# A change to a kernel

A Trainium2 kernel in raw Bass. Each change is traced through the code before it is run; then its result is given, and at the end why.

## The inputs

The reference program's inputs, by name, type and shape:

~~~text
x: float32 [6250, 96]
src: int32 [100000]
dst: int32 [100000]
edge_attr_4: float32 [100000, 4]
L0_gnn_W: float32 [96, 96]
L0_gnn_b: float32 [96]
L1_gnn_W_node: float32 [96, 96]
L1_gnn_b_node: float32 [96]
L1_gnn_g_node: float32 [96]
L1_gnn_beta_node: float32 [96]
L1_gnn_W_edge: float32 [4, 96]
L1_gnn_b_edge: float32 [96]
L1_gnn_g_edge: float32 [96]
L1_gnn_beta_edge: float32 [96]
L1_gnn_W_msg: float32 [288, 96]
L1_gnn_b_msg: float32 [96]
L1_gnn_g_msg: float32 [96]
L1_gnn_beta_msg: float32 [96]
L2_gnn_Wl1: float32 [96, 96]
L2_gnn_bl1: float32 [96]
L2_gnn_Wr1: float32 [96, 96]
L2_gnn_Wl2: float32 [96, 96]
L2_gnn_bl2: float32 [96]
L2_gnn_Wr2: float32 [96, 96]
L3_gnn_W1l: float32 [96, 96]
L3_gnn_b1: float32 [96]
L3_gnn_W1r: float32 [96, 96]
L3_gnn_W2l: float32 [96, 96]
L3_gnn_b2: float32 [96]
L3_gnn_W2r: float32 [96, 96]
~~~

## The kernel

This version passes the check below. Parts that the changes do not touch are left out, as marked.

~~~python
import math
from contextlib import ExitStack
import numpy as np
import concourse.bass as bass
from concourse import mybir
P = 128
F = 96
CH = 4
TE = CH * P
RING = 4
GT = 7
GC = GT * P
EDGE_DIM = 4
# ... lines 14 to 19 left out
PARTS = 3
AK = PARTS * PARTS * EDGE_DIM
SLOTS = 4
PACK = 4
REPEAT = 1024
NOW = 2
# ... lines 26 to 38 left out
def wait(eng, semaphore, value):
    if not (isinstance(value, int) and value <= 0):
        eng.wait_ge(semaphore, value)
# ... lines 42 to 48 left out
def build(nc, n_edges, x_in, chunk_last_in, node_rows_in, dst_cols_in, dst_before_in, dst_seq_in, src_cols_in, node_cols_in, next_row_in,
# ... lines 50 to 56 left out
    ET = edge_tiles(n_edges)
    EI = ET // RING
    EP = ET * TE
    NT = node_tiles(n_nodes)
    NG = NT // GT
# ... lines 62 to 68 left out
    EXT = joints(n_edges)
    KB = NT + EXT
    JOBS = EXT + NT
    assert n_nodes < NP and EXT == 2 and TE <= 2048 and JOBS == 51 and SLOTS == 4
    PARTS_F = PARTS * F
    PACKS = math.ceil(NT / PACK)
    SCATTERS = math.ceil(n_edges / P)
    EARLY = ET * NOW
    LATE = CN - EARLY
# ... lines 78 to 83 left out
    with ctx:
# ... lines 85 to 88 left out
        def sem(name):
            return ctx.enter_context(nc.semaphore(name))
        def ring_sems(name):
            return [sem(f"{name}{s}") for s in range(RING)]
        def sems(suffix, names):
            return {n: sem(f"{n}_{suffix}") for n in names.split()}
# ... lines 95 to 100 left out
        CELLS = JOBS * P * KB * P
        adj_all = dram("adj", [CELLS + (RING * NOW + LATE) * P, 1], f16)
        adj = adj_all[0:CELLS, :].rearrange("(t p c) a -> t p (c a)", p=P, c=KB * P)
        adj_halves = adj.rearrange("t p (h c) -> t p h c", h=2)
# ... lines 105 to 113 left out
        def node_rows(table, g):
            return table.rearrange("(k p) f -> p k f", p=P)[:, bass.ds(g * GT, GT), :]
# ... lines 116 to 133 left out
        def of_group(t, g):
            return t[:, bass.ds(g * GT, GT)]
        area = sb("area", [P, max(NT * 2 * F, 2 * RING * (TE + CH * F), SLOTS * KB * P // 2)])
        slots = area[:, 0:SLOTS * KB * P // 2].bitcast(f16).rearrange("p (s b n) -> p s b n", s=SLOTS, n=P)
# ... lines 138 to 140 left out
        assert 0 < FIRST_ENDS < NG and (NG - FIRST_ENDS) * GT * 2 * F <= RINGS_END
# ... lines 142 to 144 left out
        def parts_of(tensor):
            used = [0]
            def part(parts, width):
                used[0] += width
# ... lines 149 to 155 stand in the diff
        num_ring = ring(F, RING * TE)
        dst_rows = ring(P, RING * CH * F).rearrange("p (s c f) -> p s c f", s=RING, c=CH)
        out_ring = sb("out_ring", [P, RING, CH, 2 * F])
# ... lines 159 to 165 left out
        parts_of_y = [t[:, 0:KB * PARTS_F // 2].bitcast(bf16).rearrange("p (b c f) -> p b c f", c=PARTS, f=F)
# ... lines 167 to 188 left out
        split = parts_of(second)
        attr_f, attr_rest = split(P, EP * EDGE_DIM // P), split(P, EP * EDGE_DIM // P)
# ... lines 191 to 195 left out
        zeros = setup(P, KB * P // 4).bitcast(f16)
# ... lines 197 to 201 left out
        search_rows = [t.bitcast(i32).rearrange("p (k e) -> p k e", e=P) for t in (
            out_ring.rearrange("p s c f -> p (s c f)")[:, 0:HALF_GROUPS * GC],
            area[:, NT * 2 * F:NT * 2 * F + (NG - HALF_GROUPS) * GC])]
# ... lines 205 to 226 left out
        cell_late, is_late_repeat = late(P, LATE).bitcast(i32), late(P, LATE).bitcast(i32)
        copies_late = late(P, LATE // 2).bitcast(f16)
        tile_ready = sb("tile_ready", [1, NT], i32)
        group_stored = sb("group_stored", [1, NG], i32)
# ... lines 231 to 235 left out
        weigh = sb("weigh", [P, TE + (CH - 1) * P], bf16)
# ... lines 237 to 249 left out
        nd_sum, nd_sq = sb("nd_sum", [F, NG]), sb("nd_sq", [F, NG])
# ... lines 251 to 263 left out
        turned_in = sb("turned_in", [F + 1, 2, P])
        floor_of, above = sb("floor_of", [F, 2, P]), sb("above", [F, 2, P])
        spare = sb("spare", [P, 2])
        rest1, rest2 = sb("rest1", [P, F]), sb("rest2", [P, F])
# ... lines 268 to 273 stand in the diff
            return ps[0:parts, b, 0:width]
        def projected_pack(b):
            return ps[:, 4 + 2 * b:6 + 2 * b, :].rearrange("p b (k n) -> p (b k) n", n=2 * P)
        DECAY_BANK = 4
# ... lines 278 to 286 left out
        weights_landed, x_landed = sem("weights_landed"), sem("x_landed")
        cols_landed, seq_landed = sem("cols_landed"), sem("seq_landed")
        pool_step, consts_made = sem("pool_step"), sem("consts_made")
        dve_step = sem("dve_step")
        flag_made = sem("flag_made")
        attr_in_landed, w_split = sem("attr_in_landed"), sem("w_split")
        attr_cast, attr_left = sem("attr_cast"), sem("attr_left")
        soft_stored, later_stored = sem("soft_stored"), sem("later_stored")
        WEIGHTS = len(MATRICES) + len(BIAS) + CONVS + len(COLUMNS)
        SOFT_STORES, LATER_STORES = 3 + 2 * PARTS, 5 + CB + RING * LAST_ROUNDS
        ranks_summed, ranks_made = sem("ranks_summed"), sem("ranks_made")
        starts_made = sem("starts_made")
        lasts_landed, lasts_ready, lasts_summed, chunk_found = (
            sem("lasts_landed"), sem("lasts_ready"), sem("lasts_summed"),
            sem("chunk_found"))
        rows_landed = [sem(f"rows_landed{h}") for h in range(math.ceil(NG / 2))]
        summed_up_to, shifted, deg_made, prefix_summed = (
            sem("summed_up_to"), sem("shifted"), sem("deg_made"), sem("prefix_summed"))
        index_made, relu_made = sem("index_made"), sem("relu_made")
        coefs_made, ef_bias_summed = sem("coefs_made"), sem("ef_bias_summed")
        diags_made, rows_spread = sem("diags_made"), sem("rows_spread")
        idx_landed = sem("idx_landed")
        flags_landed, attr_landed, ranks_landed = [
            [sem(f"{name}{h}") for h in range(RING // 2)]
# ... lines 311 to 314 left out
        ends_landed = [sem(f"ends_landed{b}") for b in range(2)]
        first_ends_stored = sem("first_ends_stored")
        dst_stored = [sem(f"dst_stored{b}") for b in range(2)]
        var_summed, rooted = sem("var_summed"), sem("rooted")
        coef_var_made, coef_rooted = sem("coef_var_made"), sem("coef_rooted")
        EDGE = "turned summed back copied"
        edge = [sems(f"e{p}", EDGE + {SOFT: " hid hrelu squared maxed scored parted expd weighed wrapped",
                                      MESSAGE: " hid hrelu squared relued placed counted"}[kind])
                for p, kind in enumerate(PASSES)]
        node = [sems(f"n{p}", "copied mixed normed kept taken"
# ... lines 325 to 341 stand in the diff
        conv = sems("conv", "summed_up reduced extended posted turned evicted projected zkept split kept centred rooted"
                            " floored expd")
        def two_back(base, k):
            return base + (max(k - 1, 0) if isinstance(k, int) else k - 1)
        def pack_end(base, g):
# ... lines 347 to 352 stand in the diff
            lead(0, 0)
            for u in range(EI):
                for s in range(RING):
# ... lines 356 to 359 left out
        def two_before(step, u, s):
            if s >= 2:
                step(u, s - 2)
            elif not isinstance(u, int) or u:
                step(u - 1, RING + s - 2)
        def tile_before(step, u, s):
            if s:
                step(u, s - 1)
            elif not isinstance(u, int) or u:
                step(u - 1, RING - 1)
        def over_groups(eng, lead, lag, last=None, chain=None, steps=0, late=False):
# ... lines 371 to 375 left out
            with eng.Fori(1, NG - 1) as g:
# ... lines 377 to 385 left out
            if chain:
                chain.base, chain.n = start + steps * (NG - 1), 0
            lag(NG - 1)
            last(NG - 2)
            last(NG - 1)
# ... lines 391 to 425 left out
        def wait_for_ends(eng, p, g):
            if g >= 0:
                eng.wait_ge(ends_landed[g % 2], 16 * GT * (p * len(range(g % 2, NG, 2)) + g // 2 + 1))
# ... lines 429 to 431 left out
        def wait_for_tables(eng, p):
            if PASSES[p] == MESSAGE:
                eng.wait_ge(node[p - 1]["stored"], 16 * NG)
# ... lines 435 to 442 left out
        def _(sp):
# ... lines 444 to 446 left out
            sp.wait_ge(consts_made, 1)
# ... lines 448 to 462 left out
            for j in range(PARTS):
                rows = slice(j * PARTS * EDGE_DIM, (j + 1) * PARTS * EDGE_DIM)
                sp.dma_start(w_edge_parts[rows, :], w_part[j][rows, :]).then_inc(soft_stored, 16)
            sp.wait_ge(consts_made, 2)
# ... lines 467 to 482 left out
            def clear(tile, h):
                sp.dma_start(adj_halves[bass.ds(tile, 1), :, h, :].rearrange("a p c -> (a p) c"), zeros)\
                  .then_inc(adj_cleared, 16)
            for p, kind in enumerate(PASSES):
# ... lines 487 to 489 left out
                def load(u, h):
                    s = 2 * h
                    use, t, pair = p * EI + u, u * RING + s, u * (RING // 2) + h
                    one = bass.ds(pair, 1)
                    if kind == MESSAGE:
                        _, firsts = nc.values_load_multi_w_load_instructions(
                            first_rank[0:1, bass.ds(t * CH, 2 * CH)], engines=[mybir.EngineType.SP], min_val=0, max_val=NP,
                            skip_runtime_bounds_check_because="a count of runs, of which there are NP at most")
                    wait(sp, e["hid"], t + 2 - RING)
                    sp.dma_start(attr[:, s:s + 2, :].rearrange("p s e -> p (s e)"),
                                 attr_parts[:, bass.ds(t * TE, 2 * TE)].unsqueeze(0).to_broadcast([PARTS, PARTS * EDGE_DIM, 2 * TE]))\
# ... lines 501 to 510 left out
                    else:
# ... lines 512 to 514 left out
                        wait(sp, e["turned"], t + 2 - RING)
                        sp.dma_start(ranks[:, s:s + 2, :].rearrange("p s e -> p (s e)"),
                                     ranks_t[one, :].to_broadcast([P, 2 * TE])).then_inc(ranks_landed[h], 16)
                        for c in range(2 * CH):
# ... lines 519 to 525 stand in the diff
                    for tile in range(EI, JOBS):
                        clear(tile, 0)
                        clear(tile, 1)
                    for t in range(ET - RING * LAST_ROUNDS, ET):
                        sp.dma_start(soft_sums_t[t], zeros.bitcast(f32)[:, 0:CH * 2 * F]).then_inc(later_stored, 16)
                    sp.wait_ge(later_stored, 16 * LATER_STORES)
                    sp.wait_ge(deg_made, 1)
                    sp.dma_start(node_cols, node_cols_in).then_inc(cells_in_landed, 16)
# ... lines 534 to 539 left out
                if kind == SOFT:
# ... lines 541 to 546 left out
                    for g in range(NG):
# ... lines 548 to 554 left out
            sp.wait_ge(node[-1]["kept"], NG)
            def fill_first(j, lane, nth):
                if not (isinstance(j, int) and j < SLOTS):
                    sp.wait_ge(conv["summed_up"], j - (SLOTS - 1))
# ... lines 559 to 566 stand in the diff
                  .then_inc(joint_landed, 16)
            over_first_jobs(fill_first, sp, lambda: fill_joint(0))
            for i in range(1, EXT):
                fill_joint(i)
            sp.wait_ge(conv["summed_up"], NT - 1)
            sp.dma_start(links, adj[0:NT, :, NT * P:KB * P].rearrange("t p (e n) -> p t e n", e=EXT)).then_inc(links_landed, 16)
            for q in range(1, CONVS):
                def fill(j, lane, nth):
                    if isinstance(j, int) and j < SLOTS:
                        if q > 1:
                            sp.wait_ge(conv["summed_up"], jobs_in_front(q) - (JOBS - 1 - lane) % SLOTS)
                        elif lane < EXT:
                            sp.wait_ge(conv["summed_up"], NT - (NT - 1 - lane) % SLOTS)
# ... lines 580 to 583 left out
                    joint = isinstance(j, int) and j < EXT
                    at = NT + j if joint else j - EXT
                    width = NT if joint else KB
                    tile = adj[at, :, 0:width * P] if isinstance(at, int) else \
                        adj[bass.ds(at, 1), :, :].rearrange("a p c -> (a p) c")
                    sp.dma_start(slots[:, lane, 0:width, :].rearrange("p b n -> p (b n)"), tile).then_inc(slot_landed[lane], 16)
# ... lines 590 to 593 left out
        def _(pool):
            chain = Chain(pool, pool_step)
            nc.gpsimd.memset(x_sb[:, FULL:NT, :], 0.0).then_inc(consts_made, 1)
# ... lines 597 to 615 left out
                                    pattern=[[-1, P]], channel_multiplier=1)
            chain.do(nc.gpsimd.affine_select(out=tri_bf[:, :], in_=tri_bf[:, :], compare_op=ALU.is_ge, fill=0.0, base=0,
                                             pattern=[[1, P]], channel_multiplier=-1))
# ... lines 619 to 625 stand in the diff
            nc.gpsimd.affine_select(out=weigh[:, own_cols], in_=weigh[:, own_cols], compare_op=ALU.is_ge, fill=float(REPEAT),
                                    base=0, pattern=[[1, P]], channel_multiplier=-1)
            iota(iota_p[:, :], [[0, 1]], 1)
# ... lines 629 to 631 left out
            nc.gpsimd.iota(joint_block[:, :], pattern=[[1, EXT]], base=NT, channel_multiplier=0,
                           allow_small_or_imprecise_dtypes=True).then_inc(consts_made, 1)
            pool.wait_ge(chunk_found, 1)
            for k in range(NT):
                g = k // GT
                rows, at = (search_rows[0], k) if g < HALF_GROUPS else (search_rows[1], k - HALF_GROUPS * GT)
                pool.indirect_dma_start(out=rows[:, at, :], out_offset=None, in_=node_rows_in,
                                        in_offset=bass.IndirectOffsetOnAxis(ap=chunk_i[:, k:k + 1], axis=0))\
                    .then_inc(rows_landed[g // 2], 16)
            for p, kind in enumerate(PASSES):
# ... lines 642 to 644 left out
                else:
                    pool.wait_ge(node[p - 1]["stored"], 16 * NG)
                def gather_chunks(t, chunks):
                    s = t % RING
                    for c in chunks:
                        pool.indirect_dma_start(out=src_rows[:, s, c, :], out_offset=None, in_=gather_table[p],
                                                in_offset=bass.IndirectOffsetOnAxis(ap=src_cols[:, t * CH + c:t * CH + c + 1],
                                                                                    axis=0))\
# ... lines 653 to 656 left out
                def scatter_chunk(t, c):
                    s = t % RING
                    pool.indirect_dma_start(
                        out=adj_all, out_offset=bass.IndirectOffsetOnAxis(ap=cell_ring[:, s, c:c + 1], axis=0),
                        in_=copies_ring[:, s, c:c + 1], in_offset=None).then_inc(adj_made[s], 16)
                def scatter(t):
                    pool.wait_ge(redirected, t + 1)
                    for c in range(NOW):
                        scatter_chunk(t, c)
                def gather_and_scatter(t):
                    wait(pool, e["turned"], t - RING + 1)
                    for c in range(NOW):
                        gather_chunks(t, range(c * CH // NOW, (c + 1) * CH // NOW))
                        if c == 0:
                            pool.wait_ge(redirected, t - 3 + 1)
# ... lines 672 to 676 left out
                else:
                    pool.wait_ge(adj_cleared, 16 * 2 * JOBS)
                    for t in range(3):
                        gather(t)
                    for t in range(3, ET):
                        gather_and_scatter(t)
# ... lines 683 to 689 stand in the diff
                            in_=one_h[:, :], in_offset=None).then_inc(joint_ones_made, 16)
                def gather_ends(g):
                    if kind == SOFT:
                        rows, table = soft_ends(g), soft_sums_all
                    else:
                        rows, table = ends[:, g * GT:(g + 1) * GT, 0:F], sums_all
                    wait_for_ends(pool, p, g - 2)
                    for k in range(GT):
                        at = end_row[:, g * GT + k:g * GT + k + 1]
                        pool.indirect_dma_start(out=rows[:, k, :], out_offset=None, in_=table,
                                                in_offset=bass.IndirectOffsetOnAxis(ap=at, axis=0))\
# ... lines 701 to 708 left out
                for g in range(FIRST_ENDS if kind == SOFT else 0, NG):
                    gather_ends(g)
                if kind == MESSAGE:
                    pool.wait_ge(late_redirected, 2)
                    def batch_done(i):
                        begun = sum(min(BATCH, SCATTERS - EARLY - k * BATCH) for k in range(i % 2, i + 1, 2))
                        pool.wait_ge(late_made[i % 2], 16 * begun)
                        pool.sem_inc(adj_ready, 1)
                    for s in range(RING):
                        pool.wait_ge(adj_made[s], 16 * NOW * EI)
                    pool.wait_ge(joint_ones_made, 16 * EXT)
# ... lines 720 to 728 stand in the diff
                if kind == SOFT:
                    nc.gpsimd.iota(elsewhere_late[:, :], pattern=[[P, LATE]], base=CELLS + RING * NOW * P,
                                   channel_multiplier=1).then_inc(elsewhere_made, 1)
                    for g in range(NG):
                        pool.wait_ge(n["dst_kept"], g + 1)
                        wait_for_destinations(pool, g - 2)
                        for k in range(GT):
                            at = dst_row[:, g * GT + k:g * GT + k + 1]
                            pool.indirect_dma_start(out=dst_table, out_offset=bass.IndirectOffsetOnAxis(ap=at, axis=0),
                                                    in_=dst_bufs[g % DST_BUFS][:, k, :], in_offset=None)\
                                .then_inc(dst_stored[g % 2], 16)
        @block.tensor
        def _(pe):
            pe.wait_ge(consts_made, 2)
# ... lines 743 to 766 left out
            for p, kind in enumerate(PASSES):
# ... lines 768 to 872 left out
                if kind == SOFT:
                    turn_nodes(0)
                    mix(0)
                    for g in range(NG):
                        if g + 1 < NG:
# ... lines 878 to 880 left out
                        if g + 1 < NG:
# ... lines 882 to 884 left out
                    project_destinations(NG - 1)
                    pe.wait_ge(n["dst_kept"], NG)
                    pe.wait_ge(cells_made, 1)
# ... lines 888 to 898 left out
            def project_into(q, k, b):
                pe.wait_ge(conv["evicted"], k + (q * NT + 1))
                wait(pe, conv["split"], two_back(q * NT, k))
                wait(pe, conv["zkept"], two_back(q * NT, k))
                nc.tensor.matmul(bank(4 + b, P, 2 * F), turned_in[:, b, :], w_conv[q][:, :], start=True, stop=True)\
                  .then_inc(conv["projected"], 1)
            def turn_pack(q, g, source_of):
                wait(pe, conv["evicted"], two_packs_back(q * NT, g))
                for k in pack_tiles(g):
                    at = k % PACK * P
                    last = nc.tensor.transpose(bank(2 + g % 2, F)[:, at:at + P], source_of(k), ident[:, :])
# ... lines 910 to 916 stand in the diff
                    last = nc.tensor.matmul(projected_pack(g % 2)[:, k % PACK, 0:2 * F], turned_pack[:, g % 2, at:at + P],
                                            w_conv[q][:, :], start=True, stop=True)
                last.then_inc(conv["projected"], len(pack_tiles(g)))
            def wait_for_packs(q, s):
                whole_packs = (PACKS - 3) * PACK
                if s == 0:
                    pe.wait_ge(conv["split"], q * NT + whole_packs)
                elif s >= whole_packs and s % PACK == 0:
                    pe.wait_ge(conv["split"], q * NT + min(s + PACK, NT))
            for g in range(PACKS + 1):
                if g < PACKS:
                    pe.wait_ge(node[-1]["kept"], (pack_end(0, g) - 1) // GT + 1)
# ... lines 929 to 931 left out
            y = parts_of_y[0]
            def sum_up_first(j, lane, nth):
                pe.wait_ge(slot_landed[lane], nth * 16 + 16)
                wait(pe, conv["reduced"], j - 1)
# ... lines 936 to 941 stand in the diff
            def sum_up_joint(i):
                pe.wait_ge(conv["split"], NT)
                pe.wait_ge(conv["zkept"], NT)
# ... lines 945 to 954 left out
            def link_pack(g):
                wait(pe, conv["posted"], two_packs_back(0, g))
                for k in pack_tiles(g):
                    at = k % PACK * F
# ... lines 959 to 962 left out
                last.then_inc(linked, len(pack_tiles(g)))
            for g in range(PACKS + 2):
                if g < PACKS:
# ... lines 966 to 968 left out
                if 1 <= g <= PACKS:
                    pe.wait_ge(conv["posted"], pack_end(0, g - 1))
                    turn_pack(1, g - 1, lambda k: pack_out[:, k // PACK % 2, k % PACK, :])
            for q in range(1, CONVS):
                y = parts_of_y[q % 2]
                turn_at, project_at = (28, 38) if q % 2 else (12, 26)
                def sum_up(j, lane, nth):
                    joint = isinstance(j, int) and j < EXT
                    first = isinstance(j, int) and j == 0
                    b = (lane + q) % 2
                    uses = uses_of_slot(lane, q)
                    pe.wait_ge(slot_landed[lane], nth * 16 + 16 * (uses + 1))
                    wait(pe, conv["reduced"], j + (jobs_in_front(q) - 1))
                    if first and q > 1:
                        pe.wait_ge(conv["split"], (q + 1) * NT - 2)
                    follows = q > 1 and first or q < CONVS - 1 and not (isinstance(j, int) and j <= EXT)
                    to, k, side = (q, NT - 1, (NT - 1) % 2) if first else (q + 1, j - (EXT + 1), (lane + EXT + 1) % 2)
                    for s in range(NT if joint else KB):
                        if follows and s == turn_at:
                            pe.wait_ge(conv["posted"], k + ((to - 1) * NT + 1))
                            turn_into(to, k, side, layer_out[:, side, :])
                        if follows and s == project_at:
                            project_into(to, k, side)
                        if first and q == 1:
                            wait_for_packs(1, s)
                        if first and q > 1 and s >= NT - 2:
                            pe.wait_ge(conv["split"], q * NT + s + 1)
# ... lines 996 to 1003 left out
        def _(act):
            act.wait_ge(attr_in_landed, 32)
            for i, left in enumerate((attr_f, attr_rest, attr_rest)):
                wait(act, attr_left, i)
                nc.scalar.activation(attr_bf[i], left, ACT.Copy).then_inc(attr_cast, 1)
# ... lines 1009 to 1016 left out
            act.dma_start(next_row[:, :], next_row_in.to_broadcast([P, ET])).then_inc(cells_in_landed, 16)
            act.dma_start(next_cols[:, :], next_cols_in).then_inc(cells_in_landed, 16)
            act.wait_ge(consts_made, 2)
# ... lines 1020 to 1023 left out
            for p, kind in enumerate(PASSES):
# ... lines 1025 to 1043 left out
                def copy_back(u, s):
# ... lines 1045 to 1057 left out
                    else:
                        o = out_ring[:, s, 0:CH // 2, :].rearrange("p c f -> p (c f)")
                        nc.scalar.activation(o, bank(2 + s % 2, P, CH * F), ACT.Copy).then_inc(e["copied"], 1)
                        wait(act, e["copied"], t + 1)
                        act.dma_start(sums_t[bass.ds(t, 1), :, :].rearrange("a p n -> (a p) n"), o).then_inc(sums_stored[s], 16)
# ... lines 1063 to 1100 left out
                def keep(g):
                    act.wait_ge(n["normed"], g + 1)
                    nc.scalar.activation(of_group(x_sb, g), ng, ACT.Copy).then_inc(n["kept"], 1)
# ... lines 1104 to 1106 left out
                def copy_turned(g):
                    wait(act, n["mixed"], g)
                    act.wait_ge(n["turned"], g + 1)
                    nc.scalar.activation(fa[0:F, :], feature_major(0), ACT.Copy).then_inc(n["copied"], 1)
                def copy_result(g):
                    act.wait_ge(n["turned2"], g + 1)
                    nc.scalar.activation(node_feat[:, g * GC:(g + 1) * GC], feature_major(2), ACT.Copy).then_inc(n["copied2"], 1)
                def keep_sources(g):
                    act.wait_ge(n["src_made"], g + 1)
                    wait(act, n["stored"], g * 16)
                    nc.scalar.activation(xg, node_major(6)[:, 0:GT, 0:F], ACT.Copy).then_inc(n["src_kept"], 1)
                def keep_destinations(g):
                    act.wait_ge(n["dst_made"], g + 1)
                    wait_for_destinations(act, g - DST_BUFS)
                    nc.scalar.activation(dst_bufs[g % DST_BUFS], node_major(6)[:, 0:GT, 0:F], ACT.Copy).then_inc(n["dst_kept"], 1)
# ... lines 1122 to 1132 left out
                def norm_features(g):
                    wait(act, n["mixed"], g)
                    nc.scalar.activation(fx, node_feat[:, bass.ds(g * GC, GC)], ACT.Identity, bias=t_nd[:, :], scale=s_nd[:, :])\
                      .then_inc(n["copied"], 1)
                if kind == SOFT:
                    copy_turned(0)
                    for g in range(NG):
                        if g + 1 < NG:
# ... lines 1141 to 1147 left out
                    keep_destinations(NG - 1)
                else:
                    for g in range(NG):
# ... lines 1151 to 1154 left out
            def evict_into(q, k, b):
                act.wait_ge(conv["turned"], k + (q * NT + 1))
                wait(act, conv["projected"], two_back(q * NT, k))
                nc.scalar.activation(turned_in[0:F, b, :], bank(2 + b, F, P), ACT.Relu if q == 1 else ACT.Copy)\
                  .then_inc(conv["evicted"], 1)
            def keep_z(q, k, b):
                act.wait_ge(conv["split"], k + (q * NT + 1))
                nc.scalar.activation(z_sb[:, bass.ds(k, 1), :].rearrange("p a f -> p (a f)"), bank(4 + b, P, 2 * F)[:, F:2 * F],
                                     ACT.Copy).then_inc(conv["zkept"], 1)
            def evict_pack(q, g):
                act.wait_ge(conv["turned"], pack_end(q * NT, g))
                wait(act, conv["projected"], two_packs_back(q * NT, g))
                n = len(pack_tiles(g))
# ... lines 1168 to 1185 stand in the diff
                        return
                    k, b = j - EXT, (lane + EXT) % 2
                    if q % 2:
# ... lines 1189 to 1192 left out
                    if q == CONVS - 1:
                        if isinstance(k, int) and (k + 1) * P > n_nodes:
                            act.dma_start(out[k * P:n_nodes, :], layer_out[0:n_nodes - k * P, b, :]).then_inc(out_landed[b], 16)
                        else:
                            act.dma_start(out[bass.ds(k * P, P), :], layer_out[:, b, :]).then_inc(out_landed[b], 16)
                        return
                    if q == 1:
                        nc.scalar.activation(x_sb[:, bass.ds(k, 1), :].rearrange("p a f -> p (a f)"), layer_out[:, b, :], ACT.Copy)\
# ... lines 1201 to 1210 left out
        def _(dve):
# ... lines 1212 to 1222 left out
            dve.wait_ge(consts_made, 2)
# ... lines 1224 to 1232 left out
            chain.do(v.tensor_tensor(below[:, :], below[:, :], total[:, :], ALU.subtract))
# ... lines 1234 to 1237 left out
            v.tensor_tensor(attr_rest, attr_f, attr_bf[0], ALU.subtract).then_inc(attr_left, 1)
# ... lines 1239 to 1242 left out
            v.tensor_tensor(attr_rest, attr_rest, attr_bf[1], ALU.subtract).then_inc(attr_left, 1)
# ... lines 1244 to 1269 left out
            for g in range(NG):
                rows, at = (search_rows[0], g) if g < HALF_GROUPS else (search_rows[1], g - HALF_GROUPS)
                dve.wait_ge(rows_landed[g // 2], 16 * GT * min(2, NG - g // 2 * 2))
# ... lines 1273 to 1299 left out
            chain.do(v.tensor_tensor(end_j[:, :], end_j[:, :], end_row[:, :], ALU.bitwise_or))
            chain.do(v.tensor_scalar(end_i[:, :], end_i[:, :], 9, 9, ALU.logical_shift_right, ALU.logical_shift_left))
            chain.do(v.tensor_tensor(end_row[:, :], end_i[:, :], end_j[:, :], ALU.bitwise_or))
# ... lines 1303 to 1309 left out
            chain.do(v.tensor_tensor(below[:, :], below[:, :], total[:, :], ALU.subtract))
            chain.do(v.tensor_tensor(end_f[:, :], below[:, :], bank(3, P, NT), ALU.add))
            chain.do(v.tensor_tensor(end_f[:, :], end_f[:, :], has[:, :], ALU.subtract))
            chain.do(v.tensor_tensor(others[:, :], node_number[:, :], end_f[:, :], ALU.subtract))
            chain.do(v.tensor_scalar(others[:, :], others[:, :], all_with[:, :], None, ALU.add))
            chain.do(v.tensor_tensor(end_f[:, :], end_f[:, :], others[:, :], ALU.subtract))
# ... lines 1316 to 1320 left out
            dve.wait_ge(consts_made, 3)
            def cells_of_edges():
                dve.wait_ge(cells_in_landed, 16 * 3)
# ... lines 1324 to 1331 left out
                chain.do(v.tensor_tensor(by_tile(gap), spread(joint_row[:, :]), by_tile(w0), ALU.subtract))
# ... lines 1333 to 1340 left out
                chain.do(v.scalar_tensor_tensor(cell[:, :], node_cols, 7, low, ALU.logical_shift_left, ALU.bitwise_or))
                v.tensor_scalar(key[:, :], cell[:, :], 1 << 30, None, ALU.bitwise_or).then_inc(cells_made, 1)
                chain.do(v.tensor_scalar(joint_low[:, :], next_cols[:, :], P - 1, None, ALU.bitwise_and))
                chain.do(v.tensor_scalar(joint_tile[:, :], next_cols[:, :], 7, None, ALU.logical_shift_right))
                chain.do(v.scalar_tensor_tensor(joint_at[:, :], joint_tile[:, :], float(P), iota_p[:, :].to_broadcast([P, EXT]),
# ... lines 1346 to 1352 stand in the diff
                    whole_blocks = n if (b + n) * P <= CN else n - 1
                    chain.do(v.tensor_copy(key_rows[:, b:b + whole_blocks, :].rearrange("p b n -> p (b n)"),
                                           ps[:, 6 + b // 4, 0:whole_blocks * P]))
# ... lines 1356 to 1358 left out
            def norm_coefs(number, total, squares, count, g, beta, s, t):
                chain.do(v.reduce_sum(mu[:, :], total, axis=X))
                chain.do(v.reduce_sum(var[:, :], squares, axis=X))
                chain.do(v.tensor_scalar(mu[:, :], mu[:, :], 1.0 / count, None, ALU.mult))
                chain.do(v.tensor_tensor(tmp[:, :], mu[:, :], mu[:, :], ALU.mult))
                chain.do(v.scalar_tensor_tensor(var[:, :], var[:, :], 1.0 / count, tmp[:, :], ALU.mult, ALU.subtract))
# ... lines 1365 to 1369 left out
                chain.do(v.tensor_tensor(t[:, :], beta[:, :], tmp[:, :], ALU.subtract))
            for p, kind in enumerate(PASSES):
                e, n = edge[p], node[p]
                if kind == MESSAGE:
                    dve.wait_ge(edge[0]["squared"], ET)
                    norm_coefs(1, ef_sum[:, :], ef_sq[:, :], n_edges, col["g_edge"], col["beta_edge"], s_ef, t_ef)
# ... lines 1376 to 1379 left out
                    v.tensor_copy(weigh_words, weigh[:, :].bitcast(f32)).then_inc(constants_kept, 1)
# ... lines 1381 to 1399 left out
                def count_copies(u, s):
# ... lines 1401 to 1403 left out
                    for c in range(CH):
                        around = weigh_ps[:, (CH - 1 - c) * P:(CH - 1 - c) * P + TE]
                        last = v.scalar_tensor_tensor(same[:, c, :], keys[:, s, :], key[:, bass.ds(t * CH + c, 1)].bitcast(f32),
# ... lines 1407 to 1409 left out
                def redirect(u, s):
# ... lines 1411 to 1415 left out
                    v.tensor_scalar(cell_ring[:, s, :], cell[:, bass.ds(t * NOW, NOW)], 0, None, ALU.bitwise_or)\
                     .then_inc(marked, 1)
                    dve.wait_ge(marked, t + 1)
                    v.tensor_scalar(copies_ring[:, s, :], counted, float(REPEAT), None, ALU.min)
                    v.copy_predicated(cell_ring[:, s, :], is_repeat[:, s, :], elsewhere[:, s, :])\
                     .then_inc(redirected, 1)
# ... lines 1422 to 1461 left out
                elif kind == MESSAGE:
# ... lines 1463 to 1470 left out
                    v.copy_predicated(cell_late, is_late_repeat, elsewhere_late).then_inc(late_redirected, 1)
                if kind == MESSAGE:
# ... lines 1473 to 1481 left out
                    dve.wait_ge(n["nh_squared"], NG)
# ... lines 1483 to 1491 left out
                def layer_norm(g):
# ... lines 1493 to 1496 left out
                    v.reduce_sum(rstd[:, :], sq, axis=X).then_inc(var_summed, 1)
# ... lines 1498 to 1536 left out
            def split(source, y, done, count):
                first, second_part, third = [y[:, c, :] for c in range(PARTS)]
                chain.do(v.tensor_copy(first, source))
                chain.do(v.tensor_tensor(rest1[:, :], source, first, ALU.subtract))
                chain.do(v.tensor_copy(second_part, rest1[:, :]))
                chain.do(v.tensor_tensor(rest2[:, :], rest1[:, :], second_part, ALU.subtract))
                v.tensor_copy(third, rest2[:, :]).then_inc(done, 1)
                dve.wait_ge(done, count)
            def split_into(q, k, b):
                dve.wait_ge(conv["projected"], k + (q * NT + 1))
                split(bank(4 + b, P, F), parts_of_y[q % 2][:, bass.ds(k, 1), :, :].rearrange("p a c f -> p (a c) f"),
                      conv["split"], k + (q * NT + 1))
            def split_pack(q, g):
                dve.wait_ge(conv["projected"], pack_end(q * NT, g))
                n = len(pack_tiles(g))
                source, (left1, left2) = projected_pack(g % 2)[:, 0:n, 0:F], [r[:, 0:n, :] for r in (pack_rest1, pack_rest2)]
                first, second_part, third = [parts_of_y[q % 2][:, g * PACK:g * PACK + n, c, :] for c in range(PARTS)]
                chain.do(v.tensor_copy(first, source))
                chain.do(v.tensor_tensor(left1, source, first, ALU.subtract))
                chain.do(v.tensor_copy(second_part, left1))
                chain.do(v.tensor_tensor(left2, left1, second_part, ALU.subtract))
                v.tensor_copy(third, left2).then_inc(conv["split"], n)
                dve.wait_ge(conv["split"], pack_end(q * NT, g))
            for g in range(PACKS):
                split_pack(0, g)
            def reduce_job(j, lane, b):
                dve.wait_ge(conv["summed_up"], j + 1)
                v.tensor_reduce(whole[:, b, :], bank(lane % 2, P, PARTS_F).rearrange("p (c f) -> p f c", f=F), axis=X,
                                op=ALU.add).then_inc(conv["reduced"], 1)
                dve.wait_ge(conv["reduced"], j + 1)
            z_of = lambda k: z_sb[:, bass.ds(k, 1), :].rearrange("p a f -> p (a f)")
            def hold(j, lane, nth):
                b = lane % 2
                reduce_job(j, lane, b)
                v.scalar_tensor_tensor(z_of(j), whole[:, b, :], rdeg[:, bass.ds(j, 1)], z_of(j), ALU.mult, ALU.add)\
                 .then_inc(held, 1)
            dve.wait_ge(conv["zkept"], NT)
            def extend(i):
                dve.wait_ge(linked, i + 1)
                dve.wait_ge(held, NT if i else SLOTS + 1 + FIRST_ROUNDS * SLOTS)
                chain.do(v.tensor_reduce(whole[:, i % 2, :], bank(6 + i, P, PARTS_F).rearrange("p (c f) -> p f c", f=F), axis=X,
                                         op=ALU.add))
                split(whole[:, i % 2, :], parts_of_y[0][:, NT + i, :, :], conv["extended"], i + 1)
# ... lines 1580 to 1583 left out
            def post_pack(g):
                dve.wait_ge(linked, pack_end(EXT, g))
                wait(dve, conv["turned"], two_packs_back(NT, g))
                n = len(pack_tiles(g))
                tiles, result = slice(g * PACK, g * PACK + n), pack_out[:, g % 2, 0:n, :]
# ... lines 1589 to 1599 stand in the diff
                    acc = bank((lane + q) % 2, P, PARTS_F).rearrange("p (c f) -> p f c", f=F)
                    dve.wait_ge(conv["summed_up"], j + (jobs_in_front(q) + 1))
                    v.tensor_reduce(whole[:, b, :], acc, axis=X, op=ALU.add).then_inc(conv["reduced"], 1)
                    dve.wait_ge(conv["reduced"], j + (jobs_in_front(q) + 1))
                    if isinstance(j, int) and j < EXT:
                        split(whole[:, b, :], parts_of_y[q % 2][:, NT + j, :, :], conv["extended"], q * EXT + j + 1)
                        return
                    k = j - EXT
                    flat = lambda t: t[:, bass.ds(k, 1), :].rearrange("p a f -> p (a f)")
# ... lines 1609 to 1612 left out
                    if q == CONVS - 1:
                        if isinstance(k, int) and k < 2:
                            dve.wait_ge(conv["turned"], (q + 1) * NT)
                        else:
                            dve.wait_ge(out_landed[b], nth * 32 - (16 if b == lane else 0))
                    to = layer_out[:, b, :] if not q % 2 else mixed_in[:, b, :]
                    joining = v.scalar_tensor_tensor(to, whole[:, b, :], rdeg[:, bass.ds(k, 1)], flat(z_sb), ALU.mult, ALU.add)
                    if q % 2:
# ... lines 1621 to 1627 left out
                        v.tensor_scalar(layer_out[:, b, :], mixed_in[:, b, :], centre[:, b, 0:1], root_of[:, b:b + 1],
                                        ALU.subtract, ALU.mult).then_inc(conv["posted"], 1)
# ... lines 1630 to 1633 left out
                    if q == 2:
# ... lines 1635 to 1638 left out
                        wait(dve, conv["projected"], two_back((q + 1) * NT, k))
# ... lines 1640 to 1644 left out
def kernel(**inputs):
# ... lines 1646 to 1648 left out
    n_edges, ep = a["src"].shape[0], edge_tiles(a["src"].shape[0]) * TE
    def padded(v, fill):
        return np.concatenate([v, np.full((ep - n_edges,), fill, v.dtype)])
    w_msg = a["L1_gnn_W_msg"]
    matrices = [a["L0_gnn_W"], a["L1_gnn_W_node"], w_msg[0:F], w_msg[F:2 * F], w_msg[2 * F:3 * F]]
    rows = [a["L0_gnn_b"]]
# ... lines 1655 to 1690 left out
~~~

## The check

Each version is built for the chip and then run in the instruction-level simulator with its race detector on. The run must end, and the outputs must be finite and agree with the reference within bounds. A version can fail by a data race, a semaphore race, a deadlock, NaN or inf, wrong values, a read of memory that it has not written, or a refusal by the build. The simulator fills memory that was never written with NaN and refuses most reads of bytes that still belong to an earlier tile.

## Change 1, to the kernel above

~~~diff
--- before.py
+++ after.py
@@ -149,7 +149,7 @@
                 assert used[0] <= tensor.shape[1], (used[0], tensor.shape)
                 return tensor[0:parts, used[0] - width:used[0]]
             return part
-        HALF_GROUPS = NG // 2
+        HALF_GROUPS, HALF_BLOCKS = NG // 2, NT // 2
         ring = parts_of(area)
         src_rows = ring(P, RING * CH * F).rearrange("p (s c f) -> p s c f", s=RING, c=CH)
         sum_ring = ring(F, RING * TE)
@@ -268,6 +268,7 @@
         packed = late
         pack_rest1, pack_rest2 = [packed(P, PACK * F).rearrange("p (k f) -> p k f", f=F) for _ in range(2)]
         pack_out = packed(P, 2 * PACK * F).rearrange("p (b k f) -> p b k f", b=2, f=F)
+        pack_left1 = [pack_rest1, weigh[:, 0:2 * PACK * F].bitcast(f32).rearrange("p (k f) -> p k f", f=F)]
         turned_pack = hidden[0:F + 1, NT * F:NT * F + 2 * PACK * P].rearrange("p (b n) -> p b n", b=2)
         ps = ctx.enter_context(nc.psum_tensor("ps", [P, 8, 512], f32))
         def bank(b, parts=P, width=512):
@@ -325,17 +326,19 @@
                      + {SOFT: " prepared turned turned2 copied2 src_made src_kept dst_made dst_kept stored",
                         MESSAGE: " nh_made nh_kept nh_squared"}[kind])
                 for p, kind in enumerate(PASSES)]
-        cells_in_landed, cells_made, joint_cells_made = sem("cells_in_landed"), sem("cells_made"), sem("joint_cells_made")
+        cells_in_landed, cells_made = sem("cells_in_landed"), sem("cells_made")
         keys_turned, keys_kept, keys_stored = sem("keys_turned"), sem("keys_kept"), sem("keys_stored")
         keys_landed = [sem(f"keys_landed{h}") for h in range(RING // 2)]
-        zeros_made, adj_cleared, marked, redirected, joint_ones_made = (
-            sem("zeros_made"), sem("adj_cleared"), sem("marked"), sem("redirected"), sem("joint_ones_made"))
+        adj_cleared, marked, redirected, joint_ones_made = (
+            sem("adj_cleared"), sem("marked"), sem("redirected"), sem("joint_ones_made"))
         adj_made = [sem(f"adj_made{s}") for s in range(RING)]
         constants_kept = sem("constants_kept")
         late_redirected = sem("late_redirected")
         late_made, adj_ready = [sem(f"late_made{b}") for b in range(2)], sem("adj_ready")
         joint_landed, links_landed, linked = sem("joint_landed"), sem("links_landed"), sem("linked")
         held = sem("held")
+        last_half_landed = sem("last_half_landed")
+        part_cast, part_left = sem("part_cast"), sem("part_left")
         elsewhere_made = sem("elsewhere_made")
         slot_landed = [sem(f"slot_landed{s}") for s in range(SLOTS)]
         out_landed = [sem(f"out_landed{b}") for b in range(2)]
@@ -347,6 +350,14 @@
             return base + min((g + 1) * PACK, NT)
         def two_packs_back(base, g):
             return base + max(g - 1, 0) * PACK
+        def first_cast(g):
+            return 2 * g + 1
+        def second_cast(g):
+            return 2 * g + 2
+        def first_left(g):
+            return max(2 * g, 1)
+        def second_left(g):
+            return min(2 * g + 3, 2 * PACKS)
         def pack_tiles(g):
             return range(g * PACK, min((g + 1) * PACK, NT))
         def over_tiles(eng, lead, lag=None):
@@ -519,7 +530,7 @@
                             sp.dma_start(dst_rows[:, s + c // CH, c % CH, :], dst_table[bass.ds(firsts[c], P), :])\
                               .then_inc(window_landed[s + c // CH], 16)
                 if kind == SOFT:
-                    sp.wait_ge(zeros_made, 1)
+                    sp.wait_ge(consts_made, 3)
                 for h in range(RING // 2):
                     load(0, h)
                 if kind == SOFT:
@@ -559,8 +570,12 @@
                 batches = nc.values_load(tile_ready[0:1, bass.ds(j, 1)], engines=[mybir.EngineType.SP], min_val=1,
                                          max_val=BATCHES + 1)
                 sp.wait_ge(adj_ready, batches)
-                sp.dma_start(slots[:, lane, 0:NT, :].rearrange("p b n -> p (b n)"),
-                             adj[bass.ds(j, 1), :, 0:NT * P].rearrange("a p c -> (a p) c")).then_inc(slot_landed[lane], 16)
+                to = HALF_BLOCKS if isinstance(j, int) and j == NT - 1 else NT
+                sp.dma_start(slots[:, lane, 0:to, :].rearrange("p b n -> p (b n)"),
+                             adj[bass.ds(j, 1), :, 0:to * P].rearrange("a p c -> (a p) c")).then_inc(slot_landed[lane], 16)
+                if to < NT:
+                    sp.dma_start(slots[:, lane, to:NT, :].rearrange("p b n -> p (b n)"), adj[j, :, to * P:NT * P])\
+                      .then_inc(last_half_landed, 16)
             def fill_joint(i):
                 sp.wait_ge(adj_ready, ROWS_DONE[i])
                 sp.dma_start(joint_slots[:, i, :, :].rearrange("p b n -> p (b n)"), adj[NT + i, :, 0:NT * P])\
@@ -619,7 +634,7 @@
             nc.gpsimd.affine_select(out=shift, in_=shift, compare_op=ALU.not_equal, fill=1.0, base=1 - P,
                                     pattern=[[-1, P]], channel_multiplier=1)
             nc.gpsimd.memset(tri_bf[0:1, :], 0.0).then_inc(consts_made, 1)
-            nc.gpsimd.memset(zeros, 0.0).then_inc(zeros_made, 1)
+            nc.gpsimd.memset(zeros, 0.0)
             nc.gpsimd.memset(one_h[:, :], 1.0)
             nc.gpsimd.memset(weigh[:, early_cols], float(REPEAT))
             chain.do(nc.gpsimd.memset(weigh[:, CH * P - P:], 1.0))
@@ -683,7 +698,7 @@
                     for t in range(ET - 3, ET - 1):
                         scatter(t)
                     scatter(ET - 1)
-                    pool.wait_ge(joint_cells_made, 1)
+                    pool.wait_ge(cells_made, 2)
                     for i in range(EXT):
                         pool.indirect_dma_start(
                             out=adj_all, out_offset=bass.IndirectOffsetOnAxis(ap=joint_cell[:, i:i + 1], axis=0),
@@ -720,9 +735,10 @@
                     pool.sem_inc(adj_ready, 1)
                     for i in range(BATCHES):
                         for c in range(i * BATCH, min((i + 1) * BATCH, SCATTERS - EARLY)):
+                            rows = min(P, n_edges - (EARLY + c) * P)
                             pool.indirect_dma_start(
-                                out=adj_all, out_offset=bass.IndirectOffsetOnAxis(ap=cell_late[:, c:c + 1], axis=0),
-                                in_=copies_late[:, c:c + 1], in_offset=None).then_inc(late_made[i % 2], 16)
+                                out=adj_all, out_offset=bass.IndirectOffsetOnAxis(ap=cell_late[0:rows, c:c + 1], axis=0),
+                                in_=copies_late[0:rows, c:c + 1], in_offset=None).then_inc(late_made[i % 2], 16)
                         if i:
                             batch_done(i - 1)
                     batch_done(BATCHES - 1)
@@ -910,7 +926,10 @@
                 last.then_inc(conv["turned"], len(pack_tiles(g)))
             def project_pack(q, g):
                 pe.wait_ge(conv["evicted"], pack_end(q * NT, g))
-                wait(pe, conv["split"], two_packs_back(q * NT, g))
+                if q == 0:
+                    wait(pe, conv["split"], two_packs_back(q * NT, g))
+                elif g >= 2:
+                    pe.wait_ge(part_left, first_left(g - 2))
                 wait(pe, conv["zkept"], two_packs_back(q * NT, g))
                 for k in pack_tiles(g):
                     at = k % PACK * P
@@ -936,6 +955,8 @@
                 for s in range(NT):
                     if isinstance(j, int) and j == 0:
                         wait_for_packs(0, s)
+                    if isinstance(j, int) and j == NT - 1 and s == HALF_BLOCKS:
+                        pe.wait_ge(last_half_landed, 16)
                     last = nc.tensor.matmul(bank(lane % 2, P, PARTS_F), slots[:, lane, s, :],
                                             y[:, s, :, :].rearrange("p c f -> p (c f)"), start=s == 0, stop=s == NT - 1)
                 last.then_inc(conv["summed_up"], 1)
@@ -1168,18 +1189,39 @@
                 nc.scalar.activation(turned_pack[0:F, g % 2, 0:n * P], bank(2 + g % 2, F, n * P),
                                      ACT.Relu if q == 1 else ACT.Copy).then_inc(conv["evicted"], n)
             def keep_z_pack(q, g):
-                act.wait_ge(conv["split"], pack_end(q * NT, g))
+                if q == 0:
+                    act.wait_ge(conv["split"], pack_end(0, g))
                 n = len(pack_tiles(g))
                 nc.scalar.activation(z_sb[:, g * PACK:g * PACK + n, :], projected_pack(g % 2)[:, 0:n, F:2 * F], ACT.Copy)\
                   .then_inc(conv["zkept"], n)
-            def evict_and_keep_packs(q):
-                for g in range(PACKS):
-                    evict_pack(q, g)
-                    if g:
-                        keep_z_pack(q, g - 1)
-                keep_z_pack(q, PACKS - 1)
-            evict_and_keep_packs(0)
-            evict_and_keep_packs(1)
+            for g in range(PACKS):
+                evict_pack(0, g)
+                if g:
+                    keep_z_pack(0, g - 1)
+            keep_z_pack(0, PACKS - 1)
+            def y_part(g, c):
+                return parts_of_y[1][:, g * PACK:g * PACK + len(pack_tiles(g)), c, :]
+            def cast_first(g):
+                act.wait_ge(conv["projected"], pack_end(NT, g))
+                n = len(pack_tiles(g))
+                nc.scalar.activation(y_part(g, 0), projected_pack(g % 2)[:, 0:n, 0:F], ACT.Copy).then_inc(part_cast, 1)
+            def cast_second(g):
+                act.wait_ge(part_left, first_left(g))
+                nc.scalar.activation(y_part(g, 1), pack_left1[g % 2][:, 0:len(pack_tiles(g)), :], ACT.Copy).then_inc(part_cast, 1)
+            def cast_third(g):
+                act.wait_ge(part_left, second_left(g))
+                n = len(pack_tiles(g))
+                nc.scalar.activation(y_part(g, 2), pack_rest2[:, 0:n, :], ACT.Copy).then_inc(conv["split"], n)
+            for i in range(PACKS + 2):
+                if i < PACKS:
+                    evict_pack(1, i)
+                if 1 <= i <= PACKS:
+                    cast_second(i - 1)
+                if i >= 2:
+                    cast_third(i - 2)
+                if i < PACKS:
+                    cast_first(i)
+                    keep_z_pack(1, i)
             for q in range(1, CONVS):
                 def follow(j, lane, nth):
                     if isinstance(j, int) and j < EXT:
@@ -1346,7 +1388,7 @@
                                                 ALU.mult, ALU.add))
                 chain.do(v.scalar_tensor_tensor(joint_tile[:, :], joint_at[:, :], float(KB), joint_block[:, :], ALU.mult, ALU.add))
                 v.scalar_tensor_tensor(joint_cell[:, :], joint_tile[:, :], 7, joint_low[:, :], ALU.logical_shift_left,
-                                       ALU.bitwise_or).then_inc(joint_cells_made, 1)
+                                       ALU.bitwise_or).then_inc(cells_made, 1)
                 dve.wait_ge(keys_turned, 1)
                 for b in range(0, CB, 4):
                     n = min(4, CB - b)
@@ -1589,11 +1631,27 @@
                 chain.do(v.tensor_tensor(result, bank(g % 2, P, n * F).rearrange("p (k f) -> p k f", f=F),
                                          rdeg[:, tiles].unsqueeze(2).to_broadcast([P, n, F]), ALU.mult))
                 v.tensor_tensor(result, result, z_sb[:, tiles, :], ALU.add).then_inc(conv["posted"], n)
+            def leave_first(g):
+                dve.wait_ge(part_cast, first_cast(g))
+                dve.wait_ge(conv["zkept"], pack_end(NT, g))
+                n = len(pack_tiles(g))
+                v.tensor_tensor(pack_left1[g % 2][:, 0:n, :], projected_pack(g % 2)[:, 0:n, 0:F],
+                                parts_of_y[1][:, g * PACK:g * PACK + n, 0, :], ALU.subtract).then_inc(part_left, 1)
+            def leave_second(g):
+                dve.wait_ge(part_cast, second_cast(g))
+                if g:
+                    dve.wait_ge(conv["split"], pack_end(NT, g - 1))
+                n = len(pack_tiles(g))
+                v.tensor_tensor(pack_rest2[:, 0:n, :], pack_left1[g % 2][:, 0:n, :],
+                                parts_of_y[1][:, g * PACK:g * PACK + n, 1, :], ALU.subtract).then_inc(part_left, 1)
             post_pack(0)
-            for g in range(PACKS):
-                if g + 1 < PACKS:
-                    post_pack(g + 1)
-                split_pack(1, g)
+            for i in range(PACKS + 2):
+                if i + 1 < PACKS:
+                    post_pack(i + 1)
+                if 1 <= i <= PACKS:
+                    leave_first(i - 1)
+                if i >= 2:
+                    leave_second(i - 2)
             for q in range(1, CONVS):
                 def finish(j, lane, nth):
                     b = lane % 2
~~~

### Trace

1. Hunks in order:
 - `HALF_BLOCKS = NT // 2`. JOBS = 51 and EXT = 2 give NT = 49, NG = 7, PACKS = 13 (pack 12 has one tile), HALF_BLOCKS = 24.
 - `pack_left1`: `pack_rest1`, plus a float32 view of `weigh`.
 - Semaphores: `joint_cells_made` and `zeros_made` go; `last_half_landed`, `part_cast`, `part_left` come; four count helpers are added.
 - SP waits `consts_made` 3 instead of `zeros_made` 1.
 - `fill_first` splits the load of job 48 into blocks 0..23 and 24..48.
 - Pool: the `zeros` memset loses its increment; the joint scatter waits `cells_made` 2; late scatters use `[0:rows]`.
 - PE: `project_pack` has new waits for q = 1; `sum_up_first` waits for the last half.
 - ACT: q = 1 casts into `parts_of_y[1]`, with a new order against `keep_z_pack`.
 - DVE: `joint_cell` increments `cells_made`; `split_pack(1, g)` becomes `leave_first` and `leave_second`.

2. View of `weigh`. It has TE + 3·128 = 896 bf16 columns. The slice takes 2·4·96 = 768, which is 384 float32 = PACK·F, so it fits and is aligned. Is `weigh` still needed? The printed reader is `v.tensor_copy(weigh_words, weigh[:, :].bitcast(f32))` on DVE in the MESSAGE pass; counting then uses `weigh_ps`. The new writer is DVE, long after that pass. Some lines around `weigh` are left out, but no printed reader remains in the conv part.

3. `zeros`. Does `consts_made` 3 cover the memset? Pool increments `consts_made` at the x_sb memset, the tri_bf memset and the `joint_block` iota, all from one queue. `memset(zeros)` precedes `chain.do(nc.gpsimd.memset(weigh[:, CH * P - P:], 1.0))` and the iota. The Trainium skill's GPSIMD page says a core starts instruction N+1 only after finishing its share of N, and that completion needs all eight cores. The iota covers all partitions, so its increment follows every core's share of the memset. That page's stale-read warning concerns a Pool reader with no semaphore; here SP waits on one. No printed Pool wait between the memset and the iota depends on SP. Closed.

4. `cells_made`. The `key` write gives 1 and the later `joint_cell` write gives 2, both on DVE's queue. PE's `wait_ge(cells_made, 1)` can be met first only by the `key` write; Pool's wait for 2 needs both. Closed.

5. Late rows. `rows = min(P, n_edges - (EARLY + c) * P)`, c ending at SCATTERS - EARLY - 1. With SCATTERS = ceil(n_edges / P), the last rows value lies between 1 and 128, and earlier ones are 128. Offset and source are sliced alike. Does an omitted row matter? Only padding past n_edges is dropped, and cells never scattered hold the zeros from `clear`. `late_made` still rises by 16 per DMA, so `batch_done` counts are unchanged.

6. Job 48. With SLOTS = 4 its lane is 0. `slot_landed[0]` still gets one 16 for it; the second half uses its own semaphore, waited at s = 24 before `slots[:, lane, 24, :]` is read. Is job 48 a Python int on both sides? `over_first_jobs` is left out, but `held` is waited at SLOTS + 1 + FIRST_ROUNDS·SLOTS for all but the last stage, which fits a head of SLOTS + 1 jobs, and 49 = 5 + 4·10 + 4 leaves a tail with job 48 in it. SP and PE test the same condition. The destination blocks were used by job 44, covered by `summed_up` ≥ 45. Reuse by q = 1, lane 0: `NT - (NT-1-0) % 4` = 49, so all of job 48 is over. Closed.

7. `part_left` counts. DVE trips: i = 1 leave_first(0) → 1; i = 2 leave_first(1) → 2, leave_second(0) → 3; i = 3 leave_first(2) → 4, leave_second(1) → 5; i = 7 leave_first(6) → 12, leave_second(5) → 13; i = 13 → 24, 25; i = 14 leave_second(12) → 26. `first_left(6)` = 12, `second_left(5)` = 13, `second_left(12)` = min(27, 26) = 26. Correct.

8. `part_cast` counts. ACT: i = 0 cast_first(0) → 1; i = 1 cast_second(0) → 2, cast_first(1) → 3; i = 12 cast_second(11) → 24, cast_first(12) → 25; i = 13 cast_second(12) → 26. `first_cast(g)` = 2g+1 and `second_cast(g)` = 2g+2 agree.

9. Deadlock? In ACT trip i, `evict_pack(1, i)` needs turn(i), hence `posted` for pack i, made in DVE trip i-1 (post_pack(0) before the loop). cast_second(i-1) needs leave_first(i-1), DVE trip i, behind post_pack(i+1). That needs link(i+1), which needs `posted` of pack i-1 and PE past turn(i-1); leave_first(i-1) needs cast_first and keep_z of i-1 from ACT trip i-1. cast_third(i-2) needs leave_second(i-2), which needs cast_second(i-2) and cast_third(i-3), both in ACT trip i-1. cast_first(i) needs project(i): evicted(i) of this trip, `first_left(i-2)` and keep_z(i-2). PE's exact order of link, project and turn is left out, but PACKS + 2 trips leave project(g-2) in trip g; the link(i+2) ahead of it needs `posted` of pack i only. No cycle. On ACT and DVE the last trips 13 and 14 run only cast and leave steps, with counts present.

10. PSUM banks 4..7. The Trainium skill's PSUM page makes two readers in one bank and quadrant collide. cast_first(g) and keep_z(g) are both ACT; leave_first(g) waits `part_cast` and `zkept` up to pack_end(NT, g), so DVE reads after both. PE overwrites the pair in project(g+2) only after `first_left(g)` and zkept of pack g. For g = 0 and 1, pair readers from q = 0 and `extend` precede `linked`, `posted` and `turned`. Pack 12's pair is reused by `project_into(2, ...)`, which waits for `split` 98. Closed.

11. SBUF hazards. leave_second(g) reads DVE's own `pack_left1`; its wait for `second_cast(g)` follows cast_second, which waited for `first_left(g)`, so the read is fenced despite the Vector page's stale-read warning. leave_first(g) overwrites `pack_left1[g % 2]` after `first_cast(g)`; before that, cast_second(g-2) ran, and cast_third(g-2) waited for leave_second(g-2). `pack_rest2` is overwritten after `split` at pack_end(NT, g-1), incremented by its reader. keep_z(1, i) overwrites `z_sb` after post_pack(i) read it, through posted, turned, evicted, projected.

12. `split` now changes incrementing engine. DVE brings it to 49; ACT waited `split` 49 in `keep_z_pack(0, 12)` before its first cast. ACT brings it to 98. DVE's q = 2 increments follow PE work that waited for the q = 1 split, so the increments do not mix. The q = 1 sum reads all three parts; cast_third of a pack follows the other two on ACT.

13. Operands. ACT reads PSUM or SBUF float32 and writes bf16 to SBUF. `leave_first` takes one PSUM and one SBUF input; `leave_second` takes two SBUF inputs, which are full-height tiles as far as printed. The arithmetic is the same three-part split: cast, remainder, cast, remainder, cast. DVE's `finish` still sees `z_sb`, since leave_first(12) waited for zkept of 98.

14. No fault was found. The riskiest access is DVE's read of the projected banks beside ACT, closed by `dve.wait_ge(conv["zkept"], pack_end(NT, g))`; next is the second `pack_left1` buffer in `weigh`, whose unseen readers leave a small doubt. The forecast is a pass.

Verdict before the run: it passes the check (chance of passing: 85 in 100).

### Result

The version passed the check. It also gave the right result on a Trainium2 chip.

## Why change 1 passed

A near version failed with a data race:

~~~text
PsumBankConflict: PSUM bank conflict (core 0): Activation READ(ps) and the earlier DVE READ(ps) both use PSUM bank 4, partitions 0-31, and nothing orders them: the earlier instruction is DVE instruction #3310 and engine Activation is only synchronized with DVE instructions through #3309.
Prior Instruction I-43344 : DVE TensorCopy wait:S[projected_conv]>=4 out=[dt.bfloat16@early_set:[[14688, 128], [288, 4], [1, 96]]] in=[dt.float32@ps_set+2048:[[4096, 128], [256, 4], [1, 96]]]  update:S[dve_step]++1
[cut]
~~~

From that version to this one:

~~~diff
--- before.py
+++ after.py
@@ -1190,5 +1190,6 @@
                                      ACT.Relu if q == 1 else ACT.Copy).then_inc(conv["evicted"], n)
             def keep_z_pack(q, g):
-                act.wait_ge(conv["projected"], pack_end(q * NT, g))
+                if q == 0:
+                    act.wait_ge(conv["split"], pack_end(0, g))
                 n = len(pack_tiles(g))
                 nc.scalar.activation(z_sb[:, g * PACK:g * PACK + n, :], projected_pack(g % 2)[:, 0:n, F:2 * F], ACT.Copy)\
@@ -1216,5 +1217,4 @@
                     evict_pack(1, i)
                 if 1 <= i <= PACKS:
-                    keep_z_pack(1, i - 1)
                     cast_second(i - 1)
                 if i >= 2:
@@ -1222,4 +1222,5 @@
                 if i < PACKS:
                     cast_first(i)
+                    keep_z_pack(1, i)
             for q in range(1, CONVS):
                 def follow(j, lane, nth):
@@ -1633,4 +1634,5 @@
             def leave_first(g):
                 dve.wait_ge(part_cast, first_cast(g))
+                dve.wait_ge(conv["zkept"], pack_end(NT, g))
                 n = len(pack_tiles(g))
                 v.tensor_tensor(pack_left1[g % 2][:, 0:n, :], projected_pack(g % 2)[:, 0:n, 0:F],
~~~

The easiest place to break is PSUM banks 4 to 7, where `projected_pack(g % 2)` is read by two engines: ACT copies out the `F:2 * F` half in `keep_z_pack` and now, for q = 1, casts the `0:F` half, while DVE subtracts from the `0:F` half. The columns of `keep_z_pack` and of DVE's reads differ, but the Trainium skill's PSUM page says two engines collide by bank and quadrant, reads against reads included, so disjoint columns do not help.

Within one pack, two lines keep them apart. For q = 0 DVE still does the split, and `act.wait_ge(conv["split"], pack_end(0, g))` holds ACT back until DVE's last read. For q = 1 ACT goes first, and `dve.wait_ge(conv["zkept"], pack_end(NT, g))` in `leave_first` holds DVE until both ACT reads are done.

The near version let `keep_z_pack` wait only for `projected`. Its message names bank 4, an ACT read, and a DVE TensorCopy (I-43344) that waits `projected_conv` >= 4 and writes bf16. That matches `v.tensor_copy(first, source)` in `split_pack(0, 0)`, with `pack_end(0, 0)` = 4. The ACT reader is likely `keep_z_pack(0, 0)`; the printed part does not name its id. The q = 1 half of the near version also lacked the `zkept` wait; no run shows that conflict separately.

The trace in hindsight. The forecast was right. Step 10 decided it, naming the rule and the `zkept` wait for q = 1; it left the q = 0 guard, the one the near run broke, to a mention in step 12.

Step 8 holds in "i = 12 cast_second(11) → 24, cast_first(12) → 25". Before trip 12 the count is 23 (trip i ends at 2i + 1 from trip 1 on, so trip 11 ends at 23), so 24 and 25 do follow: recounted, they hold. The counts of step 7 hold too, ending at 26.

Steps 2, 6 and 9 rested partly on left-out lines: later readers of `weigh`, `over_first_jobs`, and PE's order of link, project and turn. The pass settles these for the checker, and the chip gave the right result.

To carry over. When work on one PSUM bank is divided between ACT and DVE, check that a semaphore orders every pair of their accesses to that bank and quadrant, reads included, in each pass that shares the helper.
